# Last routed group's second half shared among ScalarE, GpSimd and VectorE; spacing of unused slots cut to two; recurrence input matmuls issued after the expert layers

A Trainium2 kernel in raw Bass, reviewed for correctness before it was run.

## The reference

~~~python
import numpy as np
import jax
import jax.numpy as jnp
def _softmax(x, axis=-1):
    return jax.nn.softmax(x, axis=axis)
def _gelu(x):
    return jax.nn.gelu(x, approximate=True)
def _silu(x):
    return jax.nn.silu(x)
def _sigmoid(x):
    return jax.nn.sigmoid(x)
def _layernorm(x, axis=-1, eps=1e-05):
    m = jnp.mean(x, axis=axis, keepdims=True)
    v = jnp.var(x, axis=axis, keepdims=True)
    return (x - m) / jnp.sqrt(v + eps)
def _scatter_add(tgt, idx, src, axis=0):
    return tgt.at[idx].add(src)
def _segment_sum(src, seg, n):
    return jax.ops.segment_sum(src, seg, n)
kernel_name = 'mk_cond_resid_d2_seqx_r4_b4075b'
def setup_inputs(seed: int=0):
    np.random.seed(seed)
    _w = jnp.asarray
    def _rec_inputs():
        import jax
        import jax.numpy as jnp
        _rk = jax.random.key(seed)
        x = -0.000125 + 0.9999 * jax.random.normal(jax.random.fold_in(_rk, 1), (64, 64, 256), jnp.float32)
        _lenS = 64 - jax.random.randint(jax.random.fold_in(_rk, 7), (64,), 0, max(1, 64 // 4) + 1, jnp.int32)
        _lenS2 = 64 - jax.random.randint(jax.random.fold_in(_rk, 8), (64,), 0, max(1, 64 // 4) + 1, jnp.int32)
        cond_1024 = -0.00493535 + 1.00056 * jax.random.normal(jax.random.fold_in(_rk, 11), (64, 256), jnp.float32)
        return (x, cond_1024)
    x, cond_1024 = _rec_inputs()
    def _L0_cond_setup():
        import jax, jax.numpy as jnp
        from jax import lax
        import numpy as np
        B, T, U = (64, 128, 256)
        key = jax.random.key(seed)
        k1, k2, k3 = jax.random.split(key, 3)
        x = jax.random.normal(k1, (B, T, U), dtype=jnp.float32)
        h0 = jax.random.normal(k2, (B, U), dtype=jnp.float32)
        limit = float(np.sqrt(6.0 / (2 * U + 2 * U)))
        weight = jax.random.uniform(k3, (2 * U, 2 * U), minval=-limit, maxval=limit, dtype=jnp.float32)
        bias = jnp.zeros((2 * U,), dtype=jnp.float32)
        return {'x': x, 'h0': h0, 'weight': weight, 'bias': bias}
    _L0_cond_all = _L0_cond_setup()
    _L0_cond_in = {k: v for k, v in _L0_cond_all.items() if k in ('weight', 'bias')}
    del _L0_cond_all
    def _L1_cond_setup():
        import jax, jax.numpy as jnp
        import numpy as np
        NUM_EXPERTS = 4
        TOP_K = 2
        key = jax.random.key(seed)
        ks = jax.random.split(key, 16)
        B, L, D, E, H = (8, 192, 256, NUM_EXPERTS, 1024)
        s = 0.02
        return {'context_c': jax.random.normal(ks[0], (B, L, D), jnp.float32), 'time_cond': jax.random.normal(ks[1], (B, D), jnp.float32), 'gate_w': jax.random.normal(ks[2], (3 * D, E), jnp.float32) * s, 'gate_b': jnp.zeros((E,), jnp.float32), 'time_w': jax.random.normal(ks[3], (D, 2 * E), jnp.float32) * s, 'time_b': jnp.zeros((2 * E,), jnp.float32), 'ew1': jax.random.normal(ks[4], (E, D, H), jnp.float32) * s, 'eb1': jnp.zeros((E, H), jnp.float32), 'ew2': jax.random.normal(ks[5], (E, H, D), jnp.float32) * s, 'eb2': jnp.zeros((E, D), jnp.float32), 'sw1': jax.random.normal(ks[6], (D, H), jnp.float32) * s, 'sb1': jnp.zeros((H,), jnp.float32), 'sw2': jax.random.normal(ks[7], (H, D), jnp.float32) * s, 'sb2': jnp.zeros((D,), jnp.float32)}
    _L1_cond_all = _L1_cond_setup()
    _L1_cond_in = {k: v for k, v in _L1_cond_all.items() if k in ('gate_w', 'gate_b', 'time_w', 'time_b', 'ew1', 'eb1', 'ew2', 'eb2', 'sw1', 'sb1', 'sw2', 'sb2')}
    del _L1_cond_all
    return {'x': x, 'cond_1024': cond_1024, 'L0_cond_weight': _L0_cond_in['weight'], 'L0_cond_bias': _L0_cond_in['bias'], 'L1_cond_gate_w': _L1_cond_in['gate_w'], 'L1_cond_gate_b': _L1_cond_in['gate_b'], 'L1_cond_time_w': _L1_cond_in['time_w'], 'L1_cond_time_b': _L1_cond_in['time_b'], 'L1_cond_ew1': _L1_cond_in['ew1'], 'L1_cond_eb1': _L1_cond_in['eb1'], 'L1_cond_ew2': _L1_cond_in['ew2'], 'L1_cond_eb2': _L1_cond_in['eb2'], 'L1_cond_sw1': _L1_cond_in['sw1'], 'L1_cond_sb1': _L1_cond_in['sb1'], 'L1_cond_sw2': _L1_cond_in['sw2'], 'L1_cond_sb2': _L1_cond_in['sb2']}
def reference(x, cond_1024, L0_cond_weight, L0_cond_bias, L1_cond_gate_w, L1_cond_gate_b, L1_cond_time_w, L1_cond_time_b, L1_cond_ew1, L1_cond_eb1, L1_cond_ew2, L1_cond_eb2, L1_cond_sw1, L1_cond_sb1, L1_cond_sw2, L1_cond_sb2):
    import jax
    import jax.numpy as jnp
    def _L0_cond_ref(x, h0, weight, bias):
        import jax, jax.numpy as jnp
        from jax import lax
        import numpy as np
        B, T, U = (64, 128, 256)
        units = h0.shape[-1]
        def step(h, xt):
            cell_inputs = jnp.concatenate([xt, h], axis=-1)
            m = cell_inputs @ weight + bias
            g_act = m[:, :units]
            c_act = m[:, units:]
            c = jnp.tanh(c_act)
            g = jax.nn.sigmoid(g_act + 1.0)
            h_new = g * h + (1.0 - g) * c
            return (h_new, h_new)
        xs = jnp.swapaxes(x, 0, 1)
        _, ys = lax.scan(step, h0, xs)
        return jnp.swapaxes(ys, 0, 1)
    def _L1_cond_ref(context_c, time_cond, gate_w, gate_b, time_w, time_b, ew1, eb1, ew2, eb2, sw1, sb1, sw2, sb2):
        import jax, jax.numpy as jnp
        import numpy as np
        NUM_EXPERTS = 4
        TOP_K = 2
        B, L, D = context_c.shape
        E, K = (NUM_EXPERTS, TOP_K)
        L_head = L_wrist = L // 3
        head = context_c[:, :L_head]
        wrist = context_c[:, L_head:L_head + L_wrist]
        proprio = context_c[:, L_head + L_wrist:]
        full_agg = context_c.mean(axis=1)
        hp_agg = jnp.concatenate([head, proprio], axis=1).mean(axis=1)
        wp_agg = jnp.concatenate([wrist, proprio], axis=1).mean(axis=1)
        gate_in = jnp.concatenate([full_agg, hp_agg, wp_agg], axis=-1)
        gate_logits = gate_in @ gate_w + gate_b
        mod = jax.nn.silu(time_cond) @ time_w + time_b
        scale, shift = jnp.split(mod, 2, axis=-1)
        gate_logits = gate_logits * (1.0 + scale) + shift
        gate_scores = jax.nn.softmax(gate_logits, axis=-1)
        topk_w, topk_i = jax.lax.top_k(gate_scores, K)
        topk_w = topk_w / (topk_w.sum(axis=-1, keepdims=True) + 1e-08)
        onehot = (topk_i[..., None] == jnp.arange(E)[None, None, :]).astype(context_c.dtype)
        w_be = jnp.sum(topk_w[..., None] * onehot, axis=1)
        mask = np.ones((E, L), dtype=np.float32)
        mask[1, L_head:L_head + L_wrist] = 0.0
        mask[2, :L_head] = 0.0
        mask = jnp.asarray(mask)
        out = jnp.zeros_like(context_c)
        for e in range(E):
            h = jax.nn.gelu(context_c @ ew1[e] + eb1[e], approximate=True)
            y = h @ ew2[e] + eb2[e]
            out = out + w_be[:, e][:, None, None] * mask[e][None, :, None] * y
        shared = jax.nn.gelu(context_c @ sw1 + sb1, approximate=True) @ sw2 + sb2
        return out + shared
    x = x + _L0_cond_ref(x, cond_1024, L0_cond_weight, L0_cond_bias)
    x = x + _L1_cond_ref(x, cond_1024, L1_cond_gate_w, L1_cond_gate_b, L1_cond_time_w, L1_cond_time_b, L1_cond_ew1, L1_cond_eb1, L1_cond_ew2, L1_cond_eb2, L1_cond_sw1, L1_cond_sb1, L1_cond_sw2, L1_cond_sb2)
    return x
_drawn_inputs = setup_inputs
def setup_inputs(seed=0):
    import zlib
    import numpy as np
    out = dict(_drawn_inputs(seed))
    spreads = {'L0_cond_bias': (0.0, 0.1),
     'L1_cond_gate_b': (0.0, 0.1),
     'L1_cond_time_b': (0.0, 0.1),
     'L1_cond_eb1': (0.0, 0.378),
     'L1_cond_eb2': (0.0, 0.1),
     'L1_cond_sb1': (0.0, 0.1),
     'L1_cond_sb2': (0.0, 0.1)}
    factors = {}
    for name, (base, spread) in spreads.items():
        noise = np.random.default_rng([zlib.crc32(name.encode()), seed]).standard_normal(out[name].shape)
        drawn = base * np.exp(spread * noise) if base else spread * noise
        out[name] = jnp.asarray(drawn.astype(out[name].dtype))
    for name, factor in factors.items():
        out[name] = (out[name] * factor).astype(out[name].dtype)
    return out
~~~

## The kernel before

This version passed the check below.

Parts that the change does not touch are left out, as marked.

~~~python
from contextlib import ExitStack
import concourse.bass as bass
from concourse import mybir
F32 = mybir.dt.float32
F32R = mybir.dt.float32r
BF16 = mybir.dt.bfloat16
I32 = mybir.dt.int32
ALU = mybir.AluOpType
ACT = mybir.ActivationFunctionType
AX_X = mybir.AxisListType.X
P = 128
B = 64
T = 64
D = 256
K = D // P
E = 4
HID = 1024
NCH = HID // P
GT = 8
NG = T // GT
NS = NG + 1
QT = 4
SLOTS = 8
WIDE = 12
LAST = 10
APART = 3
HEAD = T // 3
PROP = T - 2 * HEAD
EARLY = [0, 5, 10]
IN_RANGE = "a slot holds the number of the one batch that took it, or 0, 1 or 2"
PHASES = [(0, 0, LAST), (1, 0, 6), (1, 6, LAST)]
LOW_LAG = 3
MAXG = (2 * B + (SLOTS - 1) * E + 3) // SLOTS
NSLOT = MAXG * WIDE
PIECE = 512
KEEP = 448
WCOLS = K * HID
RING = 3
ORDER = [E, 0, 3, 1, 2]
PROP_AT = 2 * HEAD
RUNS = [[(0, T)], [(0, HEAD), (PROP_AT, PROP)], [(HEAD, T - HEAD)], [(0, T)]]
TOKS = [sum(length for _, length in runs) for runs in RUNS]
MASKED_EXPERT = 1
assert PROP == HEAD + 1
RUN_OF = [0, 0, 3, 1, 2]
WEIGHTS_OF = [1, 1, 2, 3, 4]
LOADS = [2, None, 3, 4, None]
NQ = len(RUN_OF)
END = NQ - 1
SHORT = 5
SPLIT, SPLIT_E = 3, 2
assert RUN_OF[SPLIT] == ORDER[SPLIT_E + 1] == MASKED_EXPERT
PER = [SLOTS, SHORT, SLOTS, WIDE, LAST]
PAIR = 2 * WIDE - 1
COLS = [TOKS[e] * p - (TOKS[e] - PROP if q == SPLIT else 0) for q, (e, p) in enumerate(zip(RUN_OF, PER))]
USED = COLS[SPLIT]
COLS[SPLIT] = USED + USED % 2
MANY = 4096
LESS = SLOTS - SHORT
FEWEST = 3
NC, NJ = 7, 8
def over(values, n):
    return [v for v in values if v < B] + [MANY] * (n - sum(v < B for v in values))
GROUP_AT = [over([SLOTS * j - LESS * a for j in range(FEWEST + a // 3, B)], NC) for a in (1, 2, 3)]
# ... lines 65 to 67 left out
NCNT = len(GROUP_AT)
FIRST_RUN = [[-1, 1, 1, 0, 0, 0, FEWEST + 1 - LESS], [1, 0, 0, 0, 0, 0, FEWEST], [1, 0, 0, 1, 0, 0, FEWEST + 1],
             [1, 0, 0, 1, 1, 0, FEWEST + 2], [1, 0, 0, 1, 1, 1, FEWEST + 3]]
START_OF = [[0] * (NCNT + 1), *FIRST_RUN[1:4], FIRST_RUN[0], FIRST_RUN[4]]
COL_OF = [0, 4, 1, 2, 3, 5]
JUMP_AT = [[SLOTS * j for j in range(1, NJ + 1)], over([SLOTS * j for j in range(1, B)], NJ),
           over([PAIR * j for j in range(1, B)], NJ), over([LAST * j for j in range(1, B)], NJ)]
JUMP = [WIDE - SLOTS, WIDE - SLOTS, 1, WIDE - LAST]
CUT_AT = [j * PAIR + WIDE - 1 for j in range(3)]
assert CUT_AT[-1] + PAIR >= B and COLS[SPLIT] <= 512
POS_AT, LIST_AT = 2, 5
C_FIRST = [2, 3, 0, 1]
FIRST_PIECES = [0, 2, 4, 1, 3, 5, 6, 7]
PIECE_AT = {2: [0], 3: [1], 4: [2], 5: [3], 6: [4], 7: [5], GT: [6], GT + 1: [7]}
PUT_OFF = [[], [], [], [0, 1], [2, 3], [4, 5], [6, 7], [8, 9], [10, 11], [12, 13], [14, 15], [16, 17],
           [18, 20], [19, 21], [22], [23]]
PIECES_FIRST = (3, 4)
X_PARTS = [[0, 1], [2], [3], []]
WHOLE_AT = (2, 3, 4)
X_HIGH_AT = {1: [GT, GT + 1], 2: [GT + 2, GT + 3]}
DVE_LOW = {6: 2, 7: 5, 8: SLOTS}
BOUNDS_AT = {9: (1, 2), 10: (3, 4), 11: (5,)}
C_TRI = 0
C_IOTA = C_TRI + B
C_BIDX = C_IOTA + NSLOT
C_EIGHTS = C_BIDX + 1
C_TIE = C_EIGHTS + NCNT * NC
C_CUM = C_TIE + E * E
C_JUMP = C_CUM + (NQ + 1) * (NCNT + 1)
C_BY = C_JUMP + E * NJ
C_CUT = C_BY + E
C_MASK = C_CUT + len(CUT_AT)
C_END = C_MASK + 2
S_B1, S_B2, S_GW, S_TW, S_GB, S_TB, S_B0 = 0, 40, 50, 74, 90, 94, 102
S_END = 106
def cond_resid_kernel(nc, x, w0, head, w_exp, consts, out):
    ctx = ExitStack()
    with ctx:
        def sb(name, shape, dt=F32):
            return ctx.enter_context(nc.sbuf_tensor(name, shape, dt))
        def psum(name, shape):
            return ctx.enter_context(nc.psum_tensor(name, shape, F32))
        def sem(name):
            return ctx.enter_context(nc.semaphore(name))
        START = K * T * B
# ... lines 113 to 188 left out
        wh_first, wh_rest, wh_mid, wh_split = (
            sem(n) for n in ("wh_first", "wh_rest", "wh_mid", "wh_split"))
        x4_hi, x4_done = sem("x4_hi"), sem("x4_done")
        piece_hi, piece_done = sem("piece_hi"), sem("piece_done")
        xs_hi, xa_hi, xs_done = (sem(n) for n in ("xs_hi", "xa_hi", "xs_done"))
        c_done, tanh_c = sem("c_done"), sem("tanh_c")
        z_done, tanh_done, d_done, q_done, h_done = (sem(n) for n in ("z_done", "tanh_done", "d_done", "q_done", "h_done"))
        h1_done, hr_done, h2_done, h3_done = (sem(n) for n in ("h1_done", "hr_done", "h2_done", "h3_done"))
        x1_sum, x1_hi, x1a_hi, x1_done, seg_done = (sem(n) for n in ("x1_sum", "x1_hi", "x1a_hi", "x1_done", "seg_done"))
        l1_done, l2_done, part_done, y_read = sem("l1_done"), sem("l2_done"), sem("part_done"), sem("y_read")
        gelu_done, ghi_done, glo_done = sem("gelu_done"), sem("ghi_done"), sem("glo_done")
        silu_t, silu_done, mod_mm = sem("silu_t"), sem("silu_done"), sem("mod_mm")
        agg_done, gate_mm, nmax_done, exp_done = sem("agg_done"), sem("gate_mm"), sem("nmax_done"), sem("exp_done")
        sel_done, pos_mm, starts_done, pick_done, list_mm, batches_done = (
            sem(n) for n in ("sel_done", "pos_mm", "starts_done", "pick_done", "list_mm", "batches_done"))
        pick_w_done, weight_mm = sem("pick_w_done"), sem("weight_mm")
        dve_math, none_ready = sem("dve_math"), sem("none_ready")
        gather_done, yw_done, add_done = sem("gather_done"), sem("yw_done"), sem("add_done")
        head_add, head_ready, out_ready = sem("head_add"), sem("head_ready"), sem("out_ready")
        col_done = sem("col_done")
        NP = 2 * WCOLS // PIECE
        def w_of(i):
            return w_buf[i % 2]
        def kept(part, j, n):
            return w_of(E + 1)[:, part, j * KEEP:j * KEEP + n]
        def chunk_of(j, n, keep):
            if keep:
                return kept(0, j, n), kept(1, j, n)
            return g_hi[:, j % 2, 0:n], g_lo[:, j % 2, 0:n]
        def raw_of(j, n, keep):
            if keep and j % 4 >= 2:
                return stage[:, j % 2, 0:n]
            return g_f[:, j % 2, 0:n]
        def group_bounds(eng, which=range(1, NQ + 1)):
            eng.wait_ge(starts_done, 1)
            return [eng.value_load(starts[0:1, COL_OF[q]:COL_OF[q] + 1], min_val=0, max_val=MAXG) for q in which]
        def y_bank(r):
            return [zy[:, bass.ds(((r + 1) % 2) * K + 2 + k, 1), :].rearrange("p i n -> p (i n)") for k in range(K)]
        def phase_bank(r, i):
            return y_bank(r)[i] if i < K else y_bank(r + 1)[0]
        def parted(s):
# ... lines 230 to 245 left out
        def flat(v):
            if len(v.shape) == 5:
                return v.rearrange("p s k t b -> p (s k) (t b)")
            return v.rearrange("p k t b -> p k (t b)")
        def tokens_of(t, run, b):
            first, length = run
            return flat(t[..., first:first + length, bass.ds(b, 1)])
        def half_of(t, par, b):
            return flat(t[..., bass.ds(par * PROP_AT, PROP), bass.ds(b, 1)])
        def runs_of(e):
            at = [sum(length for _, length in RUNS[e][:i]) for i in range(len(RUNS[e]))]
            return [(run, slice(a, a + run[1])) for run, a in zip(RUNS[e], at)]
        def adds_ahead(s):
            return s if s < APART else s - APART + 1
        def slot_cols(q, s):
# ... lines 261 to 264 left out
        def _(sp):
            sp.dma_start(lead[:, START - K * 2 * D:START + S_END + K * B], head).then_inc(s_first, 16)
            sp.dma_start(raw_w0[:, 0:K], w0.rearrange("p (k n) -> p k n", k=K)).then_inc(s_wx, 16)
            sp.dma_start(acc[:, :, 0:QT], x[:, :, 0:QT]).then_inc(s_x0, 16)
            sp.dma_start(acc[:, :, QT:GT], x[:, :, QT:GT]).then_inc(s_x4, 16)
            sp.dma_start(acc[:, :, GT:T // 2], x[:, :, GT:T // 2]).then_inc(s_x1, 16)
            for n in range(len(ORDER) * NP):
                if n == NP:
                    sp.wait_ge(wx_split, K)
                    sp.wait_ge(wh_split, K)
                    sp.wait_ge(z_done, WHOLE_AT[-1] + 1)
                    sp.dma_start(acc[:, :, T // 2:T], x[:, :, T // 2:T]).then_inc(s_x2, 16)
                    sp.dma_start(con[:], consts).then_inc(s_con, 16)
                if n >= RING:
                    sp.wait_ge(piece_done, n - RING + 1)
                sp.dma_start(stage[:, n % RING], w_exp[ORDER[n // NP], :, piece_at(n)]).then_inc(piece_in[n % RING], 16)
            sp.wait_ge(head_ready, 1)
            sp.dma_start(out[:, :, 0:HEAD], acc[:, :, 0:HEAD]).then_inc(s_out, 16)
            for k in range(K):
                sp.wait_ge(out_ready, k + 1)
                sp.dma_start(out[:, k, HEAD:T], acc[:, k, HEAD:T]).then_inc(s_out, 16)
            sp.wait_ge(s_out, 16 * (1 + K))
        @block.gpsimd
        def _(pool):
            def x_low(s):
                pool.tensor_tensor(x_hl[:, 1, :, bass.ds(s, 1), :], acc[:, :, bass.ds(s, 1), :],
                                   x_hl[:, 0, :, bass.ds(s, 1), :].bitcast(F32), ALU.subtract).then_inc(xs_done, 1)
            def split_x(s, own):
                pool.tensor_copy(x_hl[:, 0, :, bass.ds(s, 1), :], acc[:, :, bass.ds(s, 1), :]).then_inc(xs_hi, 1)
                pool.wait_ge(xs_hi, own)
                x_low(s)
# ... lines 296 to 361 left out
            for c in range(T - QT, NS * NCH):
# ... lines 363 to 367 left out
                if c >= T - QT + 2:
                    pool.wait_ge(l2_done, c - 1)
                pool.wait_ge(ghi_done, c + 1)
                pool.tensor_tensor(g_lo[:, c % 2, 0:n], g_f[:, c % 2, 0:n], g_hi[:, c % 2, 0:n].bitcast(F32),
# ... lines 372 to 387 left out
            def add_group(r, q):
# ... lines 389 to 392 left out
                pool.wait_ge(y_read, r + NS)
                pool.wait_ge(add_done, r * WIDE + 1)
                for s in range(per):
                    if s:
                        pool.wait_ge(head_add, adds_ahead(s))
                    src = y_w[:, :, slot_cols(q, s)]
                    if s < per - 1:
                        dst, src = tokens_of(acc, first_run, bs[s]), src[:, :, c0]
                    else:
                        dst = half_of(acc, (group - sv[q]) % 2, bs[s])
                    pool.tensor_tensor(dst, dst, src, ALU.add).then_inc(head_add, 1)
                pool.wait_ge(head_add, per)
                pool.sem_inc(head_ready, 1)
                for s in range(per - 1):
                    pool.wait_ge(add_done, r * WIDE + 1 + adds_ahead(s))
                    dst = tokens_of(acc, second_run, bs[s])
                    pool.tensor_tensor(dst, dst, y_w[:, :, slot_cols(q, s)][:, :, c1], ALU.add).then_inc(add_done, 1 if s < per - 2 else WIDE - s)
            sv = [0] + group_bounds(pool)
            pool.wait_ge(batches_done, 1)
            for q in range(NQ):
                with pool.Fori(sv[q], sv[q + 1]) as r:
                    if q == 0:
                        with pool.If(0 < r):
                            gather(r, q)
                    else:
                        gather(r, q)
                    if q == END:
                        with pool.If(r < sv[q] + 1):
                            add_group(r, q - 1)
        def first_z(a):
            return hp[a][:, 0:2 * K * B].rearrange("p (k t b) -> p k t b", k=K, t=2)
        def z_of(s, i, buf, a):
            if isinstance(s, int) and s < 2:
                return first_z(a)[:, :, s]
            return zb[:, buf, a, :, i % QT, :]
        @block.scalar
        def _(act):
            def seed(buf, done):
                act.activation(zy[:, 2 * buf:2 * buf + 2].rearrange("p a (m n) -> p (a m) n", m=K),
                               bias_z.unsqueeze(2).to_broadcast([P, 2 * K, QT * B]), ACT.Copy).then_inc(done, 1)
            def seed_next(a):
                act.activation(zb[:, 0, a, :, 2:QT].rearrange("p m t b -> p m (t b)"),
                               bias_z[:, a * K:(a + 1) * K].unsqueeze(2).to_broadcast([P, K, (QT - 2) * B]), ACT.Copy).then_inc(seeded_next, 1)
            def seed_half(buf, a, done):
                act.activation(zy[:, 2 * buf + a].rearrange("p (m n) -> p m n", m=K),
                               bias_z[:, a * K:(a + 1) * K].unsqueeze(2).to_broadcast([P, K, QT * B]), ACT.Copy).then_inc(done, 1)
            def tanh(s, i, buf, pieces=()):
                act.wait_ge(c_done, s + 1)
                act.activation(uc[:, 1], z_of(s, i, buf, 1), ACT.Tanh).then_inc(tanh_c, 1)
                act.wait_ge(z_done, s + 1)
                act.activation(uc[:, 0], z_of(s, i, buf, 0), ACT.Tanh, scale=0.5).then_inc(tanh_done, 1)
                for n in pieces:
                    piece_high(n)
# ... lines 446 to 454 left out
            def gelu_chunk(g, j, e, n, very_first=False, keep=False):
# ... lines 456 to 462 left out
                if keep:
                    act.wait_ge(l2_done, c - NCH + 1)
                elif not very_first:
                    act.wait_ge(l2_done, c - 1)
                act.activation(chunk_of(j, n, keep)[0], raw_of(j, n, keep), ACT.Copy).then_inc(ghi_done, 1)
            def x_high(t):
                act.activation(x_hl[:, 0, :, t, :], acc[:, :, t, :], ACT.Copy).then_inc(xa_hi, 1)
            def piece_high(n):
                act.wait_ge(piece_in[n % RING], 16 * (n // RING + 1))
# ... lines 472 to 476 left out
            act.activation(hp[1][:, 0:2 * K * B].rearrange("p (k n) -> p k n", k=K),
                           par[:, S_B0 + K:S_B0 + 2 * K].unsqueeze(2).to_broadcast([P, K, 2 * B]), ACT.Copy).then_inc(seeded_first, 1)
            act.activation(uc[:, 0], h_f[:, 0], ACT.Tanh, scale=0.5).then_inc(silu_t, 1)
            for k in range(K):
                act.activation(wh[:, 0, k], raw_w0[:, K + k], ACT.Copy).then_inc(wh_first, 1)
# ... lines 482 to 487 left out
            for i in range(GT):
# ... lines 489 to 495 left out
                if i == 1:
                    act.wait_ge(s_x4, 16)
                    act.activation(x_hl[:, 0, :, QT:GT], acc[:, :, QT:GT], ACT.Copy).then_inc(x4_hi, 1)
                    act.wait_ge(opened, 3)
                    seed_half(1, 0, seeded_next)
# ... lines 501 to 505 left out
                if i:
                    act.wait_ge(x1_sum, i)
                    act.activation(x_hl[:, 0, :, i - 1, :], acc[:, :, i - 1, :], ACT.Copy).then_inc(x1a_hi, 1)
                if not early:
                    for n in PIECE_AT.get(i, []):
# ... lines 511 to 539 left out
            for q in range(NQ):
                e = RUN_OF[q]
                n = COLS[q]
                with act.Fori(sv[q], sv[q + 1]) as r:
# ... lines 544 to 546 left out
                    elif q < END:
# ... lines 548 to 550 left out
                        with act.Else():
                            for j in range(NCH):
                                gelu_chunk(r + NS, j, e, n)
                                if pieces_at(j) == [0]:
                                    act.wait_ge(l2_done, (r + NS) * NCH)
                                for m in pieces_at(j):
                                    piece_high(LOADS[q] * NP + m)
                    else:
                        with act.If(sv[q] < r):
                            gelu_chunk(r + NS, 0, e, n, keep=True)
                            act.wait_ge(y_read, r + NS)
                            seed_phase(r, 0)
                            seed_phase(r, 1)
                        with act.Else():
                            act.wait_ge(y_read, r + NS - 1)
                            seed_phase(r, 0)
                            seed_phase(r, 1)
                            gelu_chunk(r + NS, 0, e, n, keep=True)
                        for j in range(1, NCH):
                            if j == 2:
                                act.wait_ge(piece_done, len(ORDER) * NP)
                            if j == 4:
                                act.wait_ge(y_read, r + NS)
                                seed_phase(r, 2)
                            gelu_chunk(r + NS, j, e, n, keep=True)
        @block.vector
        def _(dve):
            count = [0]
            def link(ins):
                count[0] += 1
                ins.then_inc(dve_math, 1)
                dve.wait_ge(dve_math, count[0])
            def split_lo(g, j, n, keep=False):
                c = g * NCH + j
                hi, lo = chunk_of(j, n, keep)
                dve.wait_ge(ghi_done, c + 1)
                dve.tensor_tensor(lo, raw_of(j, n, keep), hi.bitcast(F32), ALU.subtract).then_inc(glo_done, 1)
            def piece_low(n):
                w = w_of(n // NP)
                dve.wait_ge(piece_hi, n + 1)
                dve.tensor_tensor(w[:, 1, piece_at(n)], stage[:, n % RING], w[:, 0, piece_at(n)].bitcast(F32),
                                  ALU.subtract).then_inc(piece_done, 1)
            def split_state(s, h):
                dve.wait_ge(h1_done, parted(s + 1))
# ... lines 595 to 600 left out
            def cell(s, i, first=False):
# ... lines 602 to 606 left out
                dve.scalar_tensor_tensor(out=d_t[:], in0=uc[:, 0], scalar=1.0, in1=d_t[:],
                                         op0=ALU.add, op1=ALU.mult).then_inc(q_done, 1)
                dve.wait_ge(q_done, s + 1)
                whole = isinstance(s, int) and s + 1 in WHOLE_AT
                if not whole:
                    dve.scalar_tensor_tensor(out=h_b[:, 0], in0=d_t[:], scalar=0.5, in1=uc[:, 1],
                                             op0=ALU.mult, op1=ALU.add).then_inc(h1_done, 1)
                if not first:
                    dve.wait_ge(x1_sum, s - 1)
                dve.scalar_tensor_tensor(out=h_f[:, 1 - i % 2], in0=d_t[:], scalar=0.5, in1=uc[:, 1],
                                         op0=ALU.mult, op1=ALU.add).then_inc(h_done, 1)
                if not whole:
                    split_state(s, h_f[:, 1 - i % 2])
            def shared_out(g, y):
                dve.wait_ge(l2_done, (g + 1) * NCH)
                dve.wait_ge(x1_done, T if isinstance(g, int) and g == NS - 1 else g * GT + QT)
                for k in range(K):
# ... lines 624 to 630 left out
            dve.tensor_scalar(hp[0][:, 0:2 * K * B].rearrange("p (k n) -> p k n", k=K),
                              par[:, S_B0:S_B0 + K].unsqueeze(2).to_broadcast([P, K, 2 * B]), 1.0, None, ALU.add).then_inc(seeded_first, 1)
            dve.tensor_scalar(bias_z[:, 0:K], par[:, S_B0:S_B0 + K], 1.0, None, ALU.add)
            dve.tensor_copy(bias_z[:, K:2 * K], par[:, S_B0 + K:S_B0 + 2 * K]).then_inc(bias_ready, 1)
# ... lines 635 to 638 left out
            link(dve.scalar_tensor_tensor(out=uc[:, 1], in0=uc[:, 0], scalar=1.0, in1=h_f[:, 0], op0=ALU.add, op1=ALU.mult))
            dve.tensor_scalar(silu, uc[:, 1], 0.5, None, ALU.mult).then_inc(silu_done, 1)
            for k in range(K):
                dve.wait_ge(wh_first, k + 1)
# ... lines 643 to 690 left out
            def gate_means():
# ... lines 692 to 696 left out
                link(dve.tensor_scalar(agg[:, 0], agg[:, 0], 1.0 / T, None, ALU.mult))
                dve.tensor_scalar(agg[:, 1:3], agg[:, 1:3], 1.0 / (HEAD + PROP), None, ALU.mult).then_inc(agg_done, 1)
            def gate_logits():
                dve.wait_ge(gate_mm, 1)
# ... lines 701 to 703 left out
                link(dve.tensor_reduce(nmax, logit, AX_X, ALU.max))
                dve.tensor_scalar(nmax, nmax, -1.0, None, ALU.mult).then_inc(nmax_done, 1)
            def gate_choice():
                dve.wait_ge(exp_done, 1)
# ... lines 708 to 717 left out
                link(dve.tensor_reduce(rank, rank4, AX_X, ALU.add))
                dve.tensor_scalar(sel, rank, 1.5, None, ALU.is_lt).then_inc(sel_done, 1)
                dve.wait_ge(sel_done, 1)
                link(dve.tensor_tensor(wsel, sel, score, ALU.mult))
# ... lines 722 to 792 left out
            dve.tensor_tensor(slot_b[0:1, WIDE:WIDE + NSLOT].rearrange("p (a n) -> p a n", n=APART),
                              lists[0:1, 0:NSLOT].rearrange("p (a n) -> p a n", n=APART), unused, ALU.max).then_inc(batches_done, 1)
            dve.wait_ge(batches_done, 1)
            gather_first()
# ... lines 797 to 799 left out
            def weigh_phase(r, q, i):
# ... lines 801 to 803 left out
                dve.tensor_tensor(
                    y_w[:, k, a * n:b * n].rearrange("p (s n) -> p s n", n=n),
                    bank[:, a * n:b * n].rearrange("p (s n) -> p s n", n=n),
                    slot_w[:, bass.ds(r * WIDE + a, b - a)].unsqueeze(2).to_broadcast([P, b - a, n]),
                    ALU.mult).then_inc(yw_done, 1)
            def weigh(r, q):
                e, n, per = RUN_OF[q], TOKS[RUN_OF[q]], PER[q] - (q == SPLIT)
                dve.wait_ge(l2_done, (r + NS + 1) * NCH)
                dve.wait_ge(add_done, (r + 1) * WIDE + 1)
                if q == END:
                    for i in range(len(PHASES)):
                        weigh_phase(r, q, i)
                else:
                    ws = slot_w[:, bass.ds(r * WIDE, per)].unsqueeze(2).to_broadcast([P, per, n])
                    for k in range(K):
# ... lines 819 to 828 left out
                        last.then_inc(yw_done, k + 1)
                dve.wait_ge(yw_done, (r + 1) * len(PHASES))
                if q == SPLIT:
                    keep = con[:, C_MASK:C_END][:, bass.ds((r - sv[q]) % 2, 1)]
                    tail = y_w[:, :, per * n + HEAD:USED]
                    dve.tensor_tensor(tail, tail, keep.unsqueeze(1).to_broadcast([P, K, 1]), ALU.mult).then_inc(y_read, 1)
                else:
                    dve.sem_inc(y_read, 1)
            def order_add(done, s):
                dve.wait_ge(add_done, done + adds_ahead(s))
            def batches(at, n):
                return nc.values_load_multi_w_load_instructions(slot_b[0:1, bass.ds(at, n)], engines=(mybir.EngineType.DVE,), min_val=0, max_val=B - 1,
                                                                  skip_runtime_bounds_check_because=IN_RANGE)[1]
            def add_slots(r, q, slots):
# ... lines 843 to 845 left out
                for s, b in zip(slots, bs):
                    if s == 0:
                        dve.wait_ge(y_read, r + NS)
                    order_add(r * WIDE + 1, s)
                    src = y_w[:, :, slot_cols(q, s)]
                    if q == SPLIT and s == WIDE - 1:
                        dst = half_of(acc, (group - sv[q]) % 2, b)
                        last = dve.tensor_tensor(dst, dst, src, ALU.add)
                    else:
                        for run, c in runs_of(e):
                            dst = tokens_of(acc, run, b)
                            last = dve.tensor_tensor(dst, dst, src[:, :, c], ALU.add)
                    last.then_inc(add_done, 1 if s < PER[q] - 1 else WIDE - s)
            def slots_at(q, per, i):
                cuts = [min((3 if q == END else 2) * c, per) for c in range(NCH)]
                return list(range(cuts[i], cuts[i + 1])) if i + 1 < len(cuts) else []
            def finish_last(r, q, bs):
                e, n = RUN_OF[q], TOKS[RUN_OF[q]]
                dve.wait_ge(add_done, (r + 1) * WIDE + 1)
                dve.tensor_copy(w_col, slot_w[:, bass.ds(r * WIDE, LAST)]).then_inc(col_done, 1)
                dve.wait_ge(col_done, 1)
                for i, (k, a, b) in enumerate(PHASES):
                    if i < len(PHASES) - 1:
                        dve.wait_ge(part_done, (r + NS) * 2 + 1 + i)
                    else:
                        dve.wait_ge(l2_done, (r + NS + 1) * NCH)
                    for s in range(a, b):
                        if s or k == 0:
                            order_add((r + 1 + k) * WIDE + 1, s)
                        dst = tokens_of(acc[:, k:k + 1], RUNS[e][0], bs[s])
                        src = phase_bank(r, i)[:, s * n:(s + 1) * n].unsqueeze(1)
                        dve.scalar_tensor_tensor(out=dst, in0=src, scalar=w_col[:, s:s + 1], in1=dst, op0=ALU.mult,
                                                 op1=ALU.add).then_inc(add_done, 1 if s < LAST - 1 else WIDE - s)
                    if b == LAST:
                        dve.wait_ge(add_done, (r + 2 + k) * WIDE + 1)
                        dve.sem_inc(out_ready, 1)
            n0 = COLS[0]
            dve.wait_ge(glo_done, NS * NCH)
            split_lo(NS, 0, n0)
            shared_out(NS - 1, y_last)
            dve.wait_ge(y_read, NS)
            dve.sem_inc(add_done, WIDE + 1)
            split_lo(NS, 1, n0)
            dve.wait_ge(weight_mm, 1)
            dve.tensor_copy(slot_w[:], lists[:, NSLOT:2 * NSLOT])
            last_bs = []
            for q in range(NQ):
                n = COLS[q]
                keep = q == END
                with dve.Fori(sv[q], sv[q + 1]) as r:
                    with dve.If(sv[q] < r):
                        for j in range(2, NCH):
                            split_lo(r + NS, j, n, keep)
                            if slots_at(q, PER[q], j - 2):
# ... lines 900 to 923 left out
        def _(pe):
            def mm(out_, lhsT, rhs, start, stop=False):
                return pe.matmul(out_, lhsT=lhsT, rhs=rhs, start=start, stop=stop, skip_group_check=True)
            def x_part(s, buf, m):
                c = slice(m * P, (m + 1) * P)
                o = zb[:, buf, m // 2, m % 2].rearrange("p t b -> p (t b)")
# ... lines 930 to 959 left out
            def h_part(s, i, buf):
                for a, ready in enumerate((h1_done, h2_done, h3_done)):
                    pe.wait_ge(ready, parted(s))
                    for m in C_FIRST:
                        o = z_of(s, i, buf, m // 2)[:, m % 2]
# ... lines 965 to 970 left out
            def h_whole(s, i):
# ... lines 972 to 977 left out
                last.then_inc(z_done, 1)
            def layer1(g, j, w, src, n, very_first=False):
                c = g * NCH + j
                if not very_first:
# ... lines 982 to 989 left out
            def layer2(g, j, w, y, n):
# ... lines 991 to 997 left out
                for m in range(K):
                    o = WCOLS + j * D + m * P
                    last = mm(y[m][:, 0:n], w[:, 0, o:o + P], g_lo[:, j % 2, 0:n], False, j == NCH - 1)
                    if j == NCH - 1 and m == 0:
                        last.then_inc(part_done, 2)
                last.then_inc(l2_done, 1)
            def phase_hi(i, j, w, y, n):
                k, a, b = PHASES[i]
                o = WCOLS + j * D + k * P
                c = slice(a * n // LAST, b * n // LAST)
                for part in range(2):
                    mm(y[i][:, c], w[:, part, o:o + P], kept(0, j, n)[:, c], False)
            def phase_lo(i, j, w, y, n):
                k, a, b = PHASES[i]
                o = WCOLS + j * D + k * P
                c = slice(a * n // LAST, b * n // LAST)
                return mm(y[i][:, c], w[:, 0, o:o + P], kept(1, j, n)[:, c], False, j == NCH - 1)
            def group_src(g):
                return lambda part, k: x_hl[:, part, k, steps_of(g), :]
            y0 = yp
            pe.wait_ge(none_ready, 1)
            none = seg[:].rearrange("p s k b -> p (s k b)").bitcast(BF16)[:, 0:P]
            for i, bank in enumerate([hp[0], hp[1], zy[:, 4], zy[:, 5], zy[:, 0], zy[:, 1]] + [zy[:, 2], zy[:, 3]] * 3):
                last = mm(bank[:, 0:512].rearrange("p (a n) -> p a n", n=P), none, none.unsqueeze(1).to_broadcast([P, 4, P]), True, True)
                if i in (1, 5, 11):
                    last.then_inc(opened, 1)
            def steps(g, last_group=False):
                head = g if isinstance(g, int) and g < 2 else None
                for i in range(GT):
                    s = g * GT + i
                    if head == 0 and i == 0:
                        first_step()
                    else:
                        if head == 0 and i == 1:
                            pe.wait_ge(wh_split, K)
                        if head == 0 and i in WHOLE_AT:
                            h_whole(s, i)
                        else:
                            h_part(s, i, i // QT)
                        if head == 0 and i == 1:
                            pe.wait_ge(silu_done, 1)
                            for k in range(K):
                                last = mm(yp[0][0:B, 0:2 * E], silu[:, k * B:(k + 1) * B], par[:, S_TW + 2 * E * k:S_TW + 2 * E * (k + 1)],
                                          k == 0, k == K - 1)
                            last.then_inc(mod_mm, 1)
# ... lines 1043 to 1047 left out
                    if head == 0 and i == 0:
                        pe.wait_ge(seeded_next, 1)
                        for m in range(K, 2 * K):
                            x_direct(2, m)
                    elif head == 0 and i == 1:
                        pe.wait_ge(seeded_next, 2)
                        for m in range(K):
                            x_direct(2, m)
                    elif head == 0 and i == 2:
                        pe.wait_ge(seeded_next, 3)
                        pe.wait_ge(x4_hi, 1)
                        pe.wait_ge(wx_hi, K)
                        x_next(0, 0, [0, 1])
                        pe.wait_ge(wx_split, K)
                        x_next(1, 0, [0, 1])
                        pe.wait_ge(seeded, 1)
                        x_next(0, 0, [2, 3])
                    elif head == 0 and i == 3:
                        pe.wait_ge(x4_done, 1)
                        x_next(1, 0, [2, 3])
                        x_next(0, 1, range(2 * K))
                    elif not (last_group and i >= QT):
                        if i % QT == 0:
                            pe.wait_ge(seeded, 2 * g + 1 + i // QT)
                            pe.wait_ge(xs_done, s + QT)
                        for m in X_PARTS[i % QT] if head == 0 else [i % QT]:
                            x_part(s - i % QT + QT, (i // QT + 1) % 2, m)
                    if head == 0:
                        if i == QT + 1:
                            pe.wait_ge(x1_done, QT)
                            pe.wait_ge(piece_done, 2)
                        for j in first_chunks(i):
                            layer1(0, j, w_of(0), group_src(0), width(0), j < 2)
                    if head != 0 and j == 0:
                        pe.wait_ge(x1_done, g * GT + QT)
                        layer1(q, j, w_of(0), group_src(q), width(q))
                    if head == 0 and i < QT + 2:
                        continue
                    if head == 0 and i == QT + 2:
                        pe.wait_ge(piece_done, 3)
                    if head == 1 and i in (2, 4):
                        pe.wait_ge(piece_done, 7 if i == 2 else NP)
                    if i < QT + 2:
                        layer2(g - 1, i + 2, w_of(0), y0, width(g - 1))
                    else:
                        if i == QT + 2 and head != 0:
                            pe.wait_ge(y_read, g)
                        layer2(g, i - QT - 2, w_of(0), y0, width(g))
            steps(0)
            steps(1)
            with pe.Fori(2, NG - 1) as g:
                steps(g)
            steps(NG - 1, True)
            sv = [0]
            for c in range(T - QT, NS * NCH):
                q, j = c // NCH, c - T + QT
                if q == NS - 1:
                    pe.wait_ge(x1_done, T)
                layer1(q, c % NCH, w_of(0), group_src(q), width(q))
                if j in BOUNDS_AT:
                    sv += group_bounds(pe, BOUNDS_AT[j])
                if j == POS_AT:
                    pe.wait_ge(sel_done, 1)
                    mm(gp[:, 2 * E:3 * E], ones_f[0:B], sel, True, True)
                    mm(gp[0:B, E:2 * E], con[0:B, C_TRI:C_TRI + B], sel, False, True).then_inc(pos_mm, 1)
                q = (c - 2) // NCH
                layer2(q, (c - 2) % NCH, w_of(0), y_last if q == NS - 1 else y0, width(q))
# ... lines 1115 to 1135 left out
            def turnover_halves(r, i, n, w, y, more):
# ... lines 1137 to 1147 left out
                for j in range(NCH - LOW_LAG, NCH):
                    pe.wait_ge(glo_done, (r + NS) * NCH + j + 1)
                    last = phase_lo(0, j, w, y, n)
                last.then_inc(part_done, 1)
                for j in range(NCH):
                    if j >= 2:
                        phase_hi(1, j, w, y, n)
                    last = phase_lo(1, j, w, y, n)
                last.then_inc(part_done, 1)
                pe.wait_ge(y_read, r + NS)
                for j in range(NCH):
                    phase_hi(2, j, w, y, n)
                    phase_lo(2, j, w, y, n).then_inc(l2_done, 1)
            n0 = COLS[0]
            turnover(-1, 1, width(NS - 1), w_of(0), y_last, 0, n0, w_of(1))
# ... lines 1163 to 1193 left out
def kernel(**inputs):
# ... lines 1195 to 1230 left out
    for name, a in (("x", x), ("w0", w0[:, 0:K * 2 * D]), ("head", head), ("w_exp", w_exp), ("consts", consts)):
        a = np.ascontiguousarray(a)
        arrays[f"in_{name}"] = a
        args.append(nc.dram_tensor(f"in_{name}", a.shape, mybir.dt.from_np(a.dtype), kind="ExternalInput").ap())
    args.append(nc.dram_tensor("out_y", (P, K, T, B), F32, kind="ExternalOutput").ap())
# ... lines 1236 to 1240 left out
~~~

## The change

The tail of the kernel was one long VectorE chain of weighted adds. For the last group, ScalarE now scales the first six slots of the second output half out of PSUM into `y_w`, and GpSimd adds them into `acc`. VectorE meanwhile adds the first half and then the remaining four slots. Unused slots now alternate between batches 0 and 1, so `APART` becomes 2, and in the steady groups TensorE issues the next steps' input matmuls after the expert layers so that they do not delay them.

~~~diff
--- before.py
+++ after.py
@@ -22,13 +22,13 @@
 QT = 4
 SLOTS = 8
 WIDE = 12
 LAST = 10
-APART = 3
+APART = 2
 HEAD = T // 3
 PROP = T - 2 * HEAD
 EARLY = [0, 5, 10]
-IN_RANGE = "a slot holds the number of the one batch that took it, or 0, 1 or 2"
+IN_RANGE = "a slot holds the number of the one batch that took it, or 0 or 1"
 PHASES = [(0, 0, LAST), (1, 0, 6), (1, 6, LAST)]
 LOW_LAG = 3
 MAXG = (2 * B + (SLOTS - 1) * E + 3) // SLOTS
 NSLOT = MAXG * WIDE
@@ -203,8 +203,9 @@
             sem(n) for n in ("sel_done", "pos_mm", "starts_done", "pick_done", "list_mm", "batches_done"))
         pick_w_done, weight_mm = sem("pick_w_done"), sem("weight_mm")
         dve_math, none_ready = sem("dve_math"), sem("none_ready")
         gather_done, yw_done, add_done = sem("gather_done"), sem("yw_done"), sem("add_done")
+        yw_last, second_add = sem("yw_last"), sem("second_add")
         head_add, head_ready, out_ready = sem("head_add"), sem("head_ready"), sem("out_ready")
         col_done = sem("col_done")
         NP = 2 * WCOLS // PIECE
         def w_of(i):
@@ -418,8 +419,18 @@
                         gather(r, q)
                     if q == END:
                         with pool.If(r < sv[q] + 1):
                             add_group(r, q - 1)
+            places = PHASES[1][2]
+            bs = nc.values_load_multi_w_load_instructions(slot_b[0:1, bass.ds(sv[NQ] * WIDE, places)], engines=(mybir.EngineType.Pool,), min_val=0, max_val=B - 1,
+                                                              skip_runtime_bounds_check_because=IN_RANGE)[1]
+            for s in range(places):
+                pool.wait_ge(yw_last, s + 1)
+                if s:
+                    pool.wait_ge(second_add, adds_ahead(s))
+                n = TOKS[RUN_OF[END]]
+                dst = tokens_of(acc[:, 1:2], RUNS[RUN_OF[END]][0], bs[s])
+                pool.tensor_tensor(dst, dst, y_w[:, 1:2, s * n:(s + 1) * n], ALU.add).then_inc(second_add, 1)
         def first_z(a):
             return hp[a][:, 0:2 * K * B].rearrange("p (k t b) -> p k t b", k=K, t=2)
         def z_of(s, i, buf, a):
             if isinstance(s, int) and s < 2:
@@ -572,8 +583,15 @@
                             if j == 4:
                                 act.wait_ge(y_read, r + NS)
                                 seed_phase(r, 2)
                             gelu_chunk(r + NS, j, e, n, keep=True)
+            n = TOKS[RUN_OF[END]]
+            act.wait_ge(col_done, 1)
+            act.wait_ge(part_done, (sv[NQ] + NS) * 2)
+            bank = zy[:, bass.ds((sv[NQ] % 2) * K + 3, 1), :].rearrange("p i n -> p (i n)")
+            for s in range(PHASES[1][2]):
+                c = slice(s * n, (s + 1) * n)
+                act.activation(y_w[:, 1, c], bank[:, c], ACT.Identity, scale=w_col[:, s:s + 1]).then_inc(yw_last, 1)
         @block.vector
         def _(dve):
             count = [0]
             def link(ins):
@@ -863,23 +881,24 @@
                 e, n = RUN_OF[q], TOKS[RUN_OF[q]]
                 dve.wait_ge(add_done, (r + 1) * WIDE + 1)
                 dve.tensor_copy(w_col, slot_w[:, bass.ds(r * WIDE, LAST)]).then_inc(col_done, 1)
                 dve.wait_ge(col_done, 1)
-                for i, (k, a, b) in enumerate(PHASES):
-                    if i < len(PHASES) - 1:
-                        dve.wait_ge(part_done, (r + NS) * 2 + 1 + i)
-                    else:
-                        dve.wait_ge(l2_done, (r + NS + 1) * NCH)
-                    for s in range(a, b):
-                        if s or k == 0:
-                            order_add((r + 1 + k) * WIDE + 1, s)
-                        dst = tokens_of(acc[:, k:k + 1], RUNS[e][0], bs[s])
-                        src = phase_bank(r, i)[:, s * n:(s + 1) * n].unsqueeze(1)
-                        dve.scalar_tensor_tensor(out=dst, in0=src, scalar=w_col[:, s:s + 1], in1=dst, op0=ALU.mult,
-                                                 op1=ALU.add).then_inc(add_done, 1 if s < LAST - 1 else WIDE - s)
-                    if b == LAST:
-                        dve.wait_ge(add_done, (r + 2 + k) * WIDE + 1)
-                        dve.sem_inc(out_ready, 1)
+                def add_place(k, s, i):
+                    dst = tokens_of(acc[:, k:k + 1], RUNS[e][0], bs[s])
+                    src = phase_bank(r, i)[:, s * n:(s + 1) * n].unsqueeze(1)
+                    return dve.scalar_tensor_tensor(out=dst, in0=src, scalar=w_col[:, s:s + 1], in1=dst, op0=ALU.mult, op1=ALU.add)
+                dve.wait_ge(part_done, (r + NS) * 2 + 1)
+                for s in range(LAST):
+                    order_add((r + 1) * WIDE + 1, s)
+                    add_place(0, s, 0).then_inc(add_done, 1)
+                dve.wait_ge(add_done, (r + 1) * WIDE + 1 + LAST)
+                dve.sem_inc(out_ready, 1)
+                dve.wait_ge(l2_done, (r + NS + 1) * NCH)
+                for s in range(PHASES[2][1], LAST):
+                    dve.wait_ge(second_add, adds_ahead(s))
+                    add_place(1, s, 2).then_inc(second_add, 1)
+                dve.wait_ge(second_add, LAST)
+                dve.sem_inc(out_ready, 1)
             n0 = COLS[0]
             dve.wait_ge(glo_done, NS * NCH)
             split_lo(NS, 0, n0)
             shared_out(NS - 1, y_last)
@@ -1020,8 +1039,14 @@
             for i, bank in enumerate([hp[0], hp[1], zy[:, 4], zy[:, 5], zy[:, 0], zy[:, 1]] + [zy[:, 2], zy[:, 3]] * 3):
                 last = mm(bank[:, 0:512].rearrange("p (a n) -> p a n", n=P), none, none.unsqueeze(1).to_broadcast([P, 4, P]), True, True)
                 if i in (1, 5, 11):
                     last.then_inc(opened, 1)
+            def x_parts(s, i, ready, parts):
+                if i % QT == 0:
+                    pe.wait_ge(seeded, ready + i // QT)
+                    pe.wait_ge(xs_done, s + QT)
+                for m in parts:
+                    x_part(s - i % QT + QT, (i // QT + 1) % 2, m)
             def steps(g, last_group=False):
                 head = g if isinstance(g, int) and g < 2 else None
                 for i in range(GT):
                     s = g * GT + i
@@ -1065,14 +1090,10 @@
                     elif head == 0 and i == 3:
                         pe.wait_ge(x4_done, 1)
                         x_next(1, 0, [2, 3])
                         x_next(0, 1, range(2 * K))
-                    elif not (last_group and i >= QT):
-                        if i % QT == 0:
-                            pe.wait_ge(seeded, 2 * g + 1 + i // QT)
-                            pe.wait_ge(xs_done, s + QT)
-                        for m in X_PARTS[i % QT] if head == 0 else [i % QT]:
-                            x_part(s - i % QT + QT, (i // QT + 1) % 2, m)
+                    elif head is not None:
+                        x_parts(s, i, 2 * g + 1, X_PARTS[i % QT] if head == 0 else [i % QT])
                     if head == 0:
                         if i == QT + 1:
                             pe.wait_ge(x1_done, QT)
                             pe.wait_ge(piece_done, 2)
@@ -1092,8 +1113,10 @@
                     else:
                         if i == QT + 2 and head != 0:
                             pe.wait_ge(y_read, g)
                         layer2(g, i - QT - 2, w_of(0), y0, width(g))
+                    if head is None and not (last_group and i >= QT):
+                        x_parts(s, i, 2 * g + 1, [i % QT])
             steps(0)
             steps(1)
             with pe.Fori(2, NG - 1) as g:
                 steps(g)
~~~

## The check

The check is the build for the chip, then a run in the instruction-level simulator with its race detector on. The run must end, and the outputs must be finite and agree with the reference within bounds. The ways it can end:

A. it passes
B. a data race: two accesses to the same memory (SBUF, PSUM or DRAM) that nothing orders, a PSUM bank conflict among them
C. a semaphore race: a wait that different increments can meet, or an increment or clear that is not ordered with a wait and can change what the wait sees
D. deadlock or hang: instructions wait on each other for ever, whether the build finds the cycle, the simulator stops, or the run times out
E. NaN or inf turns up in an output or on the way
F. wrong values: finite, but they differ from the reference by more than the check allows
G. a read of memory that was never written or still holds another tile's data, or an access out of bounds
H. the build refuses the kernel: no space, an operand or instruction that the hardware rules do not allow, or a check of the builder such as low-precision accumulation
I. the chip stops the program with an error

## The review, before the run

**TensorE order.** `x_parts` now follows `layer2` in groups 2 to NG-1.
- The buffer filled at i=0..3 is first used by `h_part` at i=4, and the one filled at i=4..7 in the next group. TensorE is in order, so both hold.
- The waits on `seeded` and `xs_done` keep their values. They were met earlier before, so nothing in the visible code closes a cycle.
- Groups 0 and 1 keep the old place, and the last group still skips i >= QT.

**APART = 2.** `adds_ahead` gives 0, 1, 1, 2, 3, ...
- Slot s may overlap only slot s-1. Adjacent unused slots hold different batches, and a used slot t holds batch t or higher.
- NSLOT = 19*12 = 228 divides by 2, and WIDE is even, so parity restarts with each group. The definition of `unused` is not shown; it presumably uses `APART`.

**ScalarE tail.**
- With r = sv[NQ]-1, `(sv[NQ] % 2) * K + 3` is `phase_bank(r, 1)`.
- `part_done >= (sv[NQ]+NS)*2` is the second half's increment, the same value as the old wait.
- TensorE's third phase writes `y_bank(r + 1)[0]` and VectorE reads `y_bank(r)[0]` and then that bank. Neither is ScalarE's bank, so there is no PSUM conflict.
- `w_col` is ordered by `col_done`.

**y_w reuse.** `col_done` follows `dve.wait_ge(add_done, (r + 1) * WIDE + 1)`, so all adds of the previous group have finished reading. GpSimd's head adds are covered because it waits on `head_add` before its `add_done` increments. GpSimd waits `yw_last >= s + 1` before each read.

**Indices and shapes.** `slot_b` is shifted by WIDE, so `sv[NQ] * WIDE` is the last group's list. n = 43, so six slots cover 258 columns, and source and destination are [P, 1, 43]. Identity with a [P,1] scale is an ordinary fp32 activation.

**First half.** Ten unit increments meet `(r + 1) * WIDE + 1 + LAST`. The adds touch only `acc[:, 0:1]`, so they are disjoint from GpSimd's `acc[:, 1:2]`.

**second_add: least trust.** Two engines increment it. GpSimd gives six increments (slots 0 to 5) and VectorE four (slots 6 to 9). VectorE runs:

`dve.wait_ge(second_add, adds_ahead(s))`
`add_place(1, s, 2).then_inc(second_add, 1)`

- Slot 6 waits for 5. Only GpSimd's slots 0 to 4 can supply that, so GpSimd's slot 5 may still be in flight.
- Slot 7 waits for 6. The sixth increment may be GpSimd's slot 5 or VectorE's own slot 6. Nothing orders these two: `l2_done` comes from TensorE, and VectorE waits on nothing else from GpSimd here.
- Slots 8 and 9 wait for 7 and 8, and the same doubt applies. VectorE's own adds can stand in for the missing GpSimd add.

A count means "slots up to s-2 are done" only if increments arrive in slot order. That holds with one engine, but not across this handover. If slots 5 and 7 are both unused, both name batch 1, and both read and write `acc[:, 1]` there. A wait met by 5 + VectorE's slot 6 then allows a lost update. The weight is zero, but a stale write-back could still matter if the other access were not zero; in any case the access is unordered.

The third phase's matmuls probably outlast GpSimd's six short adds, so values would likely come out right in practice. That is timing and not ordering. Elsewhere the handover is complete before a second engine increments: `dve.wait_ge(glo_done, NS * NCH)` precedes VectorE's `split_lo(NS, 0, n0)`, and `pool.wait_ge(add_done, r * WIDE + 1)` precedes GpSimd's adds. Here a wait for 6 (`PHASES[1][2]`) before slot 6 would have closed it.

The final `dve.wait_ge(second_add, LAST)` needs all ten increments and is sound, so the output DMA is ordered. There is no deadlock, as the total is exactly 10. Numerics are in substance unchanged.

A 22%, B 9%, C 60%, D 2%, E 1%, F 2%, G 1%, H 2%, I 1%.
Forecast: C.

## The result

The version failed with a semaphore race.

~~~text
SemaphoreRace: DVE (I-11217) waits for semaphore $174 second_add >= 6, which can be met by Pool (I-2128) (incremented it to 6) and also by DVE (I-6640) (incremented it to 7): on hardware the wait may pass after either.
~~~

## The repair

A later version passed the same check. Against the failing version:

~~~diff
--- before.py
+++ after.py
@@ -198,19 +198,19 @@
         l1_done, l2_done, part_done, y_read = sem("l1_done"), sem("l2_done"), sem("part_done"), sem("y_read")
         gelu_done, ghi_done, glo_done = sem("gelu_done"), sem("ghi_done"), sem("glo_done")
         silu_t, silu_done, mod_mm = sem("silu_t"), sem("silu_done"), sem("mod_mm")
         agg_done, gate_mm, nmax_done, exp_done = sem("agg_done"), sem("gate_mm"), sem("nmax_done"), sem("exp_done")
         sel_done, pos_mm, starts_done, pick_done, list_mm, batches_done = (
             sem(n) for n in ("sel_done", "pos_mm", "starts_done", "pick_done", "list_mm", "batches_done"))
         pick_w_done, weight_mm = sem("pick_w_done"), sem("weight_mm")
         dve_math, none_ready = sem("dve_math"), sem("none_ready")
         gather_done, yw_done, add_done = sem("gather_done"), sem("yw_done"), sem("add_done")
-        yw_last, second_add = sem("yw_last"), sem("second_add")
+        yw_last, second_add, third_add = sem("yw_last"), sem("second_add"), sem("third_add")
         head_add, head_ready, out_ready = sem("head_add"), sem("head_ready"), sem("out_ready")
         col_done = sem("col_done")
         NP = 2 * WCOLS // PIECE
         def w_of(i):
             return w_buf[i % 2]
         def kept(part, j, n):
             return w_of(E + 1)[:, part, j * KEEP:j * KEEP + n]
         def chunk_of(j, n, keep):
             if keep:
@@ -887,22 +887,24 @@
                     src = phase_bank(r, i)[:, s * n:(s + 1) * n].unsqueeze(1)
                     return dve.scalar_tensor_tensor(out=dst, in0=src, scalar=w_col[:, s:s + 1], in1=dst, op0=ALU.mult, op1=ALU.add)
                 dve.wait_ge(part_done, (r + NS) * 2 + 1)
                 for s in range(LAST):
                     order_add((r + 1) * WIDE + 1, s)
                     add_place(0, s, 0).then_inc(add_done, 1)
                 dve.wait_ge(add_done, (r + 1) * WIDE + 1 + LAST)
                 dve.sem_inc(out_ready, 1)
                 dve.wait_ge(l2_done, (r + NS + 1) * NCH)
+                dve.wait_ge(second_add, PHASES[2][1])
                 for s in range(PHASES[2][1], LAST):
-                    dve.wait_ge(second_add, adds_ahead(s))
-                    add_place(1, s, 2).then_inc(second_add, 1)
-                dve.wait_ge(second_add, LAST)
+                    if s - PHASES[2][1] >= APART:
+                        dve.wait_ge(third_add, adds_ahead(s - PHASES[2][1]))
+                    add_place(1, s, 2).then_inc(third_add, 1)
+                dve.wait_ge(third_add, LAST - PHASES[2][1])
                 dve.sem_inc(out_ready, 1)
             n0 = COLS[0]
             dve.wait_ge(glo_done, NS * NCH)
             split_lo(NS, 0, n0)
             shared_out(NS - 1, y_last)
             dve.wait_ge(y_read, NS)
             dve.sem_inc(add_done, WIDE + 1)
             split_lo(NS, 1, n0)
             dve.wait_ge(weight_mm, 1)
~~~

## Which parts matter

Each of these was run through the same check:

- only the part of the repair at lines 207 to 207 (from `yw_last, second_add = sem("yw_last"), sem("second_add")`) of the failing version: failed with a semaphore race, as before

## Why

**The fault.** In the failing version two engines count on one semaphore, `second_add`. GpSimd adds slots 0 to 5 of the second half, since `places = PHASES[1][2]` is 6. Each add carries `.then_inc(second_add, 1)`, which gives six increments.

VectorE then adds slots 6 to 9 with

`dve.wait_ge(second_add, adds_ahead(s))`
`add_place(1, s, 2).then_inc(second_add, 1)`

which gives four more. The last wait on another engine before that loop is `dve.wait_ge(l2_done, (r + NS + 1) * NCH)`. That semaphore comes from TensorE and says nothing of these GpSimd adds.

**The arithmetic.** With `APART = 2`, `adds_ahead(s)` is `s - 1` for s of 2 and more. VectorE's waits are therefore 5, 6, 7 and 8 for slots 6 to 9, and then `LAST`, which is 10. A wait for 6 occurs once, at slot 7, so that is the wait in the message.

- Slot 6 starts at count 5. Only GpSimd's slots 0 to 4 can supply that, so GpSimd's slot 5 may still be running.
- The sixth increment can then be GpSimd's slot 5 or VectorE's own slot 6.
- In the simulated order GpSimd raised the count to 6 and VectorE raised it to 7. Nothing forces that order, so the tool names both: Pool "incremented it to 6" and DVE "incremented it to 7".

The count is meant to say that all slots up to s-2 are finished. It says so only if increments arrive in slot order, and across the handover from GpSimd to VectorE they need not. GpSimd's own waits reach only 4, a count that GpSimd's own adds reach before VectorE's first increment can come, so they are clear. The last wait needs all ten increments, so it is clear too.

**The repair.** Two things change in `finish_last`.

- `dve.wait_ge(second_add, PHASES[2][1])` before the loop waits for 6. VectorE no longer increments `second_add`, so only GpSimd's sixth increment can meet it. All six of these GpSimd adds are then complete before VectorE's slot 6.
- VectorE's four adds count on their own semaphore, `third_add`. Slots 6 and 7 need no further wait. Slots 8 and 9 wait for 1 and 2 of VectorE's own increments, and the end waits for 4.

This is a cure and does not merely silence the check: the missing order between the engines is now stated. Moving VectorE to `third_add` without the wait for 6 should quiet this message yet leave GpSimd's six adds unordered against VectorE's slots 6 to 9 and against the last `out_ready` increment (not run).

The line that declares `third_add` only makes the name available. Alone it failed as before, so the part in `finish_last` decides. That part cannot stand without the declaration.

The ScalarE scaling, `APART = 2` and the moved `x_parts` stay in the passing version. They are not what the check refused. In this fault `APART` sets the numbers in the waits; it also sets the spacing of the unused slots.

**Not settled.** No run separates the wait for 6 from the second semaphore. With the old shared `second_add` kept, the wait for 6 before slot 6 alone would put GpSimd's sixth increment ahead of VectorE's first. That looks sufficient (not run).

## On a chip

The wait can pass early on a chip as well: the Trainium skill's architecture page (The Big Picture) says that the engines run in parallel and synchronise only through semaphores, so VectorE's slot 7 or 9 could run beside GpSimd's slot 5. Whether a value would change is not shown: slot 5 shares a batch with slots 7 and 9 apparently only when they are unused, and the review's statement that such weights are zero rests on lines left out. If they are zero, both writes would leave the same number.

## The review in hindsight

The review was right, and the deciding step was to list each VectorE wait with the increments that could reach it: "Slot 7 waits for 6. The sixth increment may be GpSimd's slot 5 or VectorE's own slot 6." That is the very pair and the very count in the tool's message. Its remark that a wait for 6 before slot 6 would close the gap matches the line that the repair adds.

One flaw lies in the estimate of harm. It speaks of "a lost update" and says a stale write-back "could still matter if the other access were not zero", but did not finish the case. GpSimd's slots 0 to 4 are already complete when VectorE starts its slot 6, so only slot 5 is open. By the review's own account of the lists, slot 5 shares a batch with 7 or 9 only when they are unused, so both terms would be zero. The letter does not depend on this.

## What to carry to other kernels

When a chain of adds on one engine is split between two, list every wait on the shared counter with the engines whose increments could bring it to that count. A threshold below the full count that means "these slots are done" holds only while no other slot's increment can stand in for one of theirs. At the handover, wait for the first engine's full count before the second engine's first access, and let the second engine count on its own semaphore, as the passing version does. A semaphore from a third engine does not order the two unless that engine itself waited for the first engine's work; TensorE's `l2_done` here did not order them.
